# A change to a kernel

A Trainium2 kernel in raw Bass. Each change is traced through the code before it is run; then its result is given, and at the end why.

## The inputs

From the reference program:

~~~python
kernel_name = 'mk_gnn_preln_d4_gnn_r8_56a604'
~~~

The reference program's inputs, by name, type and shape:

~~~text
x: float32 [384, 512]
src: int32 [12672]
dst: int32 [12672]
edge_attr_128: float32 [12672, 128]
edge_type_2: int32 [12672]
L0_gnn_Wq: float32 [512, 512]
L0_gnn_Wk: float32 [512, 512]
L0_gnn_Wv: float32 [512, 512]
L0_gnn_bq: float32 [512]
L0_gnn_bk: float32 [512]
L0_gnn_bv: float32 [512]
L1_gnn_basis1: float32 [30, 512, 512]
L1_gnn_att1: float32 [2, 30]
L1_gnn_gate_w1: float32 [2, 512, 1]
L1_gnn_root1: float32 [512, 512]
L1_gnn_bias1: float32 [512]
L1_gnn_basis2: float32 [30, 512, 512]
L1_gnn_att2: float32 [2, 30]
L1_gnn_gate_w2: float32 [2, 512, 1]
L1_gnn_root2: float32 [512, 512]
L1_gnn_bias2: float32 [512]
L2_gnn_W1: float32 [512, 1024]
L2_gnn_att_src1: float32 [8, 128]
L2_gnn_att_dst1: float32 [8, 128]
L2_gnn_b1: float32 [1024]
L2_gnn_W2: float32 [1024, 512]
L2_gnn_att_src2: float32 [8, 64]
L2_gnn_att_dst2: float32 [8, 64]
L2_gnn_b2: float32 [512]
L3_gnn_W1: float32 [512, 640]
L3_gnn_b1: float32 [512]
L3_gnn_W2: float32 [512, 512]
L3_gnn_b2: float32 [512]
L3_gnn_W_ih: float32 [1536, 512]
L3_gnn_W_hh: float32 [1536, 512]
L3_gnn_b_ih: float32 [1536]
L3_gnn_b_hh: float32 [1536]
L3_gnn_gamma: float32 [512]
L3_gnn_beta: float32 [512]
L3_gnn_run_mean: float32 [512]
L3_gnn_run_var: float32 [512]
~~~

## The kernel

This version passes the check below. Parts that the changes do not touch are left out, as marked.

~~~python
from contextlib import ExitStack
import concourse.bass as bass
import concourse.mybir as mybir
from concourse.alu_op_type import AluOpType as ALU
ACT = mybir.ActivationFunctionType
AX_X = mybir.AxisListType.X
F32 = mybir.dt.float32
F32R = mybir.dt.float32r
BF16 = mybir.dt.bfloat16
F16 = mybir.dt.float16
I32 = mybir.dt.int32
P = 128
N = 384
NT = N // P
F = 512
FC = F // P
E = 12672
ET = E // P
ED = 128
HEADS = 8
D0 = F // HEADS
BASES = 30
REL = 2
# ... lines 24 to 28 left out
HALF = F // 2
SLOT = 2048
GR = 64
PJ = BASES // 2
PM = 3
TB = PJ // PM
PB = HALF // GR * TB
PS, DS = 4, 4
# ... lines 37 to 43 left out
LB = 9
WIN = 128
LW = 27
STEP = 105
PAD = 12
LAG = 3
EA = 6
XR, AHEAD = 6, 3
# ... lines 52 to 57 stand in the diff
    return [m for m in range(NB) if P * t - SLACK < per * (m + 1) and P * (t + 1) + SLACK > per * m]
VISITS = [(t, m) for t in range(ET) for m in blocks_of(t)]
FIRST = [min(v for v, (t, b) in enumerate(VISITS) if b == m) for m in range(NB)]
LAST = [max(v for v, (t, b) in enumerate(VISITS) if b == m) for m in range(NB)]
PLAIN = [sum(1 for u in range(v + 1) if u not in LAST) for v in range(len(VISITS))]
UPTO = [max(v for v, (u, b) in enumerate(VISITS) if u == t) + 1 for t in range(ET)]
def build(nc, a, out):
    with ExitStack() as ctx:
        def sb(name, shape, dt=F32):
            return ctx.enter_context(nc.sbuf_tensor(name, shape, dt))
        def sem(name):
            return ctx.enter_context(nc.semaphore(name))
# ... lines 70 to 76 stand in the diff
            return w_mix[l][:, (r * FC + c) * F:(r * FC + c + 1) * F]
        with nc.sbuf_tensor("node_head", [P, 7168], F32), nc.sbuf_tensor("gxr", [P, 2, NT, F], F32R) as gxr:
            gx_hi, gx_lo = gxr[:, 0], gxr[:, 1]
        node = sb("node", [P, 10752])
# ... lines 81 to 86 stand in the diff
        yT = node[:, 4096:7168].rearrange("p (g n) -> p g n", g=REL * FC)
        oh = node[:, 8576:10304].bitcast(BF16)
        oh_s = oh[:, 0:SR * N].rearrange("p (k n) -> p k n", k=SR)
        oh_d = oh[:, SR * N:SR * N + VR * 2 * BW].rearrange("p (k e n) -> p k e n", k=VR, e=2)
        x = sb("x", [P, NT, F])
        h = sb("h", [P, NT, F])
        hT = sb("hT", [P, FC, N])
        att = h[:, :, 0:N]
# ... lines 95 to 100 left out
        dst_f = sb("dst_f", [P, ET])
        dstw_f = sb("dstw_f", [P, ET])
# ... lines 103 to 105 left out
        mixc = sb("mixc", [P, 2, BASES, REL])
        pairc = sb("pairc", [P, 2, PJ, REL])
# ... lines 108 to 119 left out
        hsum = sb("hsum", [P, FC])
# ... lines 121 to 124 left out
        ga_w = [mixm[:, 18432:22528].rearrange("p (c n) -> p c n", c=FC),
                mixm[:, 0:4096].rearrange("p (c n) -> p c n", c=2 * FC)]
        ga_wT = [mixm[:, 14336:18432].rearrange("p (j n) -> p j n", j=HEADS),
                 mixm[:, 4096:8192].rearrange("p (j n) -> p j n", j=FC)]
        ga_b = mixm[:, 8192:9728]
        C = [C1, C2]
        hx = [node[:, 0:NT * HEADS * (c + 1)].rearrange("p (t h n) -> p t h n", t=NT, h=HEADS) for c in C]
        o_ga = [node[:, 3096:6168].rearrange("p (t n) -> p t n", t=NT),
                node[:, 1560:3096].rearrange("p (t n) -> p t n", t=NT)]
        oT = node[:, 6168:9240].rearrange("p (c n) -> p c n", c=2 * FC)
        far = node[:, 9240:10392].rearrange("p (t n) -> p t n", t=NT)
        wa = [sb("wa0", [P, FC, 40]), sb("wa1", [P, 2 * FC, 40])]
        ga_a1 = sb("ga_a1", [P, FC, 40])
        waT = [mixm[0:40, 13696:14208], mixm[0:40, 14336:15360]]
        aT = mixm[0:40, 13696:14080]
        pick = sb("pick", [48, HEADS], F32R)
        pick2 = sb("pick2", [48, 2, HEADS])
        acols = sb("acols", [P, NT, 40])
        rfull = sb("rfull", [P, NT, 2, HEADS])
        rcols = sb("rcols", [P, NT, 2, 32], F32R)
        far_max = sb("far_max", [P, NT, HEADS])
        far_m = sb("far_m", [P, NT, HEADS])
        as02 = sb("as02", [P, NT, HEADS])
        den = sb("den", [P, 2, NT])
# ... lines 149 to 155 stand in the diff
        w1b = sb("w1b", [P, F])
        b_hh = rows[:].rearrange("p a n -> p (a n)")
        b_ih = mixm[:, 8192:9728]
        b1 = mixm[:, 9728:10240]
        agg = mixm[:, 0:1536].rearrange("p (t n) -> p t n", t=NT)
        aggT = mixm[:, 1536:3072].rearrange("p (c n) -> p c n", c=FC)
        ls_exp = mixm[:, 4096:5632].rearrange("p (t n) -> p t n", t=NT)
        mT = mixm[:, 4096:5632].rearrange("p (c n) -> p c n", c=FC)
        bn_rows = mixm[:, 5632:6656].rearrange("p (a n) -> p a n", a=2)
        gh = node[:, 0:4608].rearrange("p (t n) -> p t n", t=NT)
        got = [node[:, 4608:9216].rearrange("p (q n) -> p q n", q=LB),
               mixm[:, 18432:23040].rearrange("p (q n) -> p q n", q=LB)]
        ea = [node[:, 9216:10368].rearrange("p (m n) -> p m n", m=LB // LC),
              mixm[:, 24576:25728].rearrange("p (m n) -> p m n", m=LB // LC)]
        tmp = node[:, 4608:9216].rearrange("p (q n) -> p q n", q=LB)
        pre = [mixm[:, o:o + F] for o in (1536, 2048, 2560, 3584, 6656, 7168)]
        idx = sb("idx", [P, ET], I32)
        bn = sb("bn", [P, 5, FC])
        bn_ve = sb("bn_ve", [P, FC])
        bn_y0 = sb("bn_y0", [P, FC])
        bn_y1 = sb("bn_y1", [P, FC])
        bn_s = sb("bn_s", [P, 2, FC])
        with nc.sbuf_tensor("early", [P, 1472], F32) as early:
            src_f, v_f, typ0, start_f, lo_f, hi_f = (early[:, ET * n:ET * (n + 1)] for n in range(6))
            edge_i = early[:, 6 * ET:9 * ET].bitcast(I32).rearrange("p (e n) -> p e n", e=3)
            keys = early[:, 9 * ET:9 * ET + N].bitcast(F16).rearrange("p (e n) -> p e n", e=2)
            v7 = early[:, 9 * ET + N:9 * ET + N + NT * D0].rearrange("p (t n) -> p t n", t=NT)
        aT_both = sb("aT_both", [40, N], F32R)
        aT_hi, aT_lo = aT_both[0:HEADS, :], aT_both[32:32 + HEADS, :]
        rT = sb("rT", [48, N], F32R)
        rest = sb("rest", [P, 704])
        ga_a = [rest[:, 0:320].rearrange("p (j n) -> p j n", j=HEADS), ga_a1]
        with nc.sbuf_tensor("mats", [P, 4, NT, N], F32) as mats:
            cnt, cntT = mats[:, 0], mats[:, 1]
        with nc.sbuf_tensor("mats_head", [P, 2, NT, N], F32), nc.sbuf_tensor("counts", [P, 2, NT, N], F32R) as counts:
            c0T, c1T = counts[:, 0], counts[:, 1]
        m_hi = sb("m_hi", [P, 3, F], F32R)
        m_lo = sb("m_lo", [P, 3, F], F32R)
        oh_r = sb("oh_r", [P, 3, N], F32R)
        ex = [mats[:, 1 + k] for k in range(3)]
        ex += [mixm[:, 10240 + k * NT * N:10240 + (k + 1) * NT * N].rearrange("p (t n) -> p t n", t=NT)
               for k in range(XR - 3)]
        zs = mixm[:, 3072:3584]
        sq = [at.rearrange("p (e n) -> p e n", e=3) for at in (mixm[:, 7680:8064], node[:, 10368:10752])]
        oh_w = oh_r[:].rearrange("p k (e n) -> p k e n", e=3)
        nodes_dram = nc.dram_tensor("nodes_scratch", (N, F), F32, kind="Internal").ap()
# ... lines 202 to 208 stand in the diff
        out_cnt = sem("out_cnt")
        out_mm = sem("out_mm")
        out_set = sem("out_set")
        sums_ok = sem("sums_ok")
        ident_ok = sem("ident_ok")
        v_step = sem("v_step")
        s_step = sem("s_step")
# ... lines 216 to 221 left out
        hT_v = sem("hT_v")
        hT_s = sem("hT_s")
        hsum_ok = sem("hsum_ok")
# ... lines 225 to 242 left out
        o7_mm = sem("o7_mm")
        gate_mm = sem("gate_mm")
        gate_ok = sem("gate_ok")
        gx_hi_ok = sem("gx_hi_ok")
# ... lines 247 to 252 left out
        p_used = sem("p_used")
# ... lines 254 to 259 left out
        ld_gaa = sem("ld_gaa")
# ... lines 261 to 265 left out
        ld_ea = [[sem(f"ld_ea{e}_{m}") for m in range(LB // LC)] for e in range(2)]
        ld_got = [[sem(f"ld_got{e}_{m}") for m in range(LB // LC)] for e in range(2)]
# ... lines 268 to 298 left out
        bn_ok = sem("bn_ok")
# ... lines 300 to 303 left out
        gh_mm = sem("gh_mm")
# ... lines 305 to 328 left out
        bank = [ps[:, b, :] for b in range(8)]
        def bank3(b, w):
            return bank[b][:, 0:NT * w].rearrange("p (t n) -> p t n", t=NT)
        def cols(t):
            return slice(t * P, (t + 1) * P)
# ... lines 334 to 338 left out
        mean = node[:, 5888:5888 + F - D0]
# ... lines 340 to 344 left out
        GB = [2, 3, 1, 2, 3, 1, 2, 3, 1]
        NB3 = [7, 0, 1]
        HALVES = [slice(0, HALF), slice(HALF, F)]
        GK = [(2 + k) % 8 for k in range(12)]
        GI = {(t, e): 3 * t + e + 1 + (e == 2 and t == NT - 1) for t in range(NT) for e in range(3)}
        GP = [(t, c) for t in range(NT) for c in (HALVES if t == NT - 1 else [slice(0, F)])]
        block = ctx.enter_context(nc.Block())
        @block.sync
        def _(sp):
# ... lines 354 to 369 stand in the diff
            sp.dma_start(rows[:, 1:3], a["rows"][1:3].partition_broadcast(P)).then_inc(ld_l1, 16)
            for b in range(PS, 10):
                load_p(b)
            sp.dma_start(roots, a["roots"]).then_inc(ld_l1, 16)
            for b in range(10, 2 * PB):
                load_p(b)
            sp.wait_ge(rg_mm, NT)
            sp.dma_start(idx[:], a["edge"][:, 0, :]).then_inc(ld_idx, 16)
            for g in range(2):
                sp.dma_start(ga_a[g][:, :, :], a["ga_a"][:, HEADS * g:HEADS * g + HEADS // (g + 1)]).then_inc(ld_gaa, 16)
            sp.dma_start(ga_wT[0], a["ga_w1T"]).then_inc(ld_gaT[0], 16)
            sp.dma_start(w1b[:], a["w1b"]).then_inc(ld_l3, 16)
            sp.dma_start(bn[:], a["bn"]).then_inc(ld_gaa, 16)
            sp.wait_ge(p_used, 2 * PB)
            sp.dma_start(ga_w[0], a["ga_w1"]).then_inc(ld_ga[0], 16)
            sp.dma_start(ga_b, a["ga_b"].partition_broadcast(P)).then_inc(ld_gab, 16)
            sp.dma_start(b1, a["b1"].partition_broadcast(P)).then_inc(ld_l3, 16)
            sp.wait_ge(mix_done, 4 * BASES + 2 * LU)
            sp.dma_start(ga_wT[1], a["ga_w2T"]).then_inc(ld_gaT[1], 16)
            sp.dma_start(ga_w[1], a["ga_w2"]).then_inc(ld_ga[1], 16)
            sp.wait_ge(rg_mm, 2 * NT)
            sp.dma_start(w1a, a["w1a"]).then_inc(ld_l3, 16)
            sp.wait_ge(x2_ok, NT)
            sp.dma_start(b_hh, a["b_hh"].partition_broadcast(P)).then_inc(ld_l3, 16)
            sp.wait_ge(hx_mm, 2 * NT)
            sp.dma_start(w_hh, a["w_hh"]).then_inc(ld_l3, 16)
            sp.dma_start(w2, a["w2"]).then_inc(ld_ih, 16)
            def edges(i):
                e = i % 2
                for m in range(LB // LC):
                    if i >= 2:
                        sp.wait_ge(sum_ok, (i - 2) * LB + LC * m + LC)
                    at = i * (LB // LC) + m
# ... lines 403 to 408 left out
            sp.dma_start(b_ih, a["b_ih"].partition_broadcast(P)).then_inc(ld_b3, 16)
# ... lines 410 to 412 left out
            for i in range(1, ET // LB):
# ... lines 414 to 419 left out
        def _(pool):
# ... lines 421 to 424 left out
            for f, end in ((lo_f, 0), (hi_f, 1)):
                t = 0
                while t < ET:
                    edge = min(blocks_of(t)) if end == 0 else max(blocks_of(t)) + 1
                    u = t
                    while u < ET and edge == (min(blocks_of(u)) if end == 0 else max(blocks_of(u)) + 1):
# ... lines 431 to 433 left out
            for w in range(0, ET, LW):
                nc.gpsimd.memset(start_f[:, w:min(w + LW, ET)], float(STEP * (w // LW) - PAD))
            nc.gpsimd.iota(pidx[:], [[0, 1]], base=0, channel_multiplier=1,
                           allow_small_or_imprecise_dtypes=True).then_inc(consts, 1)
            def load_d(k):
                if k >= DS:
                    pool.wait_ge(mix_done, 4 * (k - DS) + 4)
                pool.dma_start(ring_d[:, k % DS, :], a["basis_d"][k]).then_inc(ld_d[k % DS], 16)
            def spread_out(l):
                for j in range(PJ):
# ... lines 444 to 446 left out
                    if j % PM == PM - 1:
# ... lines 448 to 452 left out
            pool.dma_start(rows[:, 0], a["rows"][0].partition_broadcast(P)).then_inc(ld_row0, 16)
            pool.wait_ge(ld_l0, 32)
            for k in range(DS):
                load_d(k)
            spread_out(1)
            for k in range(DS, 2 * DB):
                load_d(k)
            for n in range(2 * HEADS):
                pool.wait_ge(exg_ok, n + 1)
                hd = n % HEADS
                nc.gpsimd.tensor_tensor(ex[hd % XR], ex[hd % XR], cnt, ALU.mult).then_inc(pg_ok, 1)
            pool.wait_ge(pn_st, 16)
# ... lines 465 to 470 stand in the diff
                        out=got[e][:, q, :], out_offset=None, in_=nodes_dram,
# ... lines 472 to 480 stand in the diff
            def ln_act(s, before=None):
                act.wait_ge(ln_var, s + 1)
                nc.scalar.activation(lnv[:], ve[:], ACT.Ln).then_inc(s_step, 1)
                act.wait_ge(s_step, (s if before is None else before) + 1)
                nc.scalar.activation(y0[:], lnv[:], ACT.Exp, scale=-0.5).then_inc(ln_y, 1)
                act.wait_ge(ln_scale, s + 1)
                for t in (0, 2):
                    nc.scalar.activation(h[:, t, :], x[:, t, :], ACT.Relu, bias=nbias[:, t:t + 1],
                                         scale=rstd[:, t:t + 1]).then_inc(h_ok, 1)
            def hT_act(s):
                for c in (1, 3):
                    act.wait_ge(hT_mm, FC * s + c + 1)
                    nc.scalar.copy(hT[:, c, :], bank[HB[s][c]][:, 0:N]).then_inc(hT_s, 1)
            def rows_out(n):
                act.wait_ge(p_used, TB * (n + 1))
                l, q = divmod(n, HALF // 64)
# ... lines 497 to 614 left out
            for e in range(2):
                act.wait_ge(bnr_mm, e + 1)
                nc.scalar.copy(bn_rows[:, e, :], bank[(7, 0)[e]]).then_inc(bn_ok, 1)
# ... lines 618 to 626 left out
            def window_out(w):
                act.wait_ge(scat, min((w + 1) * LW, ET))
# ... lines 629 to 648 left out
            def upper_all():
                for q in range(LB):
                    upper(0, 0, q, True)
                with act.Fori(0, ET // LB // 2) as j:
                    for e in (1, 0):
                        for q in range(LB):
                            upper(j * (2 * LB) + (2 - e) * LB, e, q, False)
            def upper_windows():
# ... lines 657 to 660 left out
                for t in range(ET):
                    if t and t % 3 == 0 and 2 <= t // 3 + 1 < ET // 3:
# ... lines 663 to 665 left out
                    upper(t - t % LB, t // LB % 2, t % LB, t < LB)
                    if t + 6 < ET:
                        square(t + 6)
                window_out((ET - 1) // LW)
# ... lines 670 to 698 left out
        def _(dve):
# ... lines 700 to 704 left out
            def ln_vec(s, fill=(), ready=None):
                for t in range(NT):
                    if ready is not None:
# ... lines 708 to 728 left out
            def hT_vec(s):
                for c in (0, 2):
                    dve.wait_ge(hT_mm, FC * s + c + 1)
                    nc.vector.tensor_copy(hT[:, c, :], bank[HB[s][c]][:, 0:N]).then_inc(hT_v, 1)
            flat = mixc[:].rearrange("p l b r -> p (l b) r")
            def mix(u, rels=range(REL)):
                layer, b = divmod(u, BASES)
                k = u // 2
                dve.wait_ge(ld_d[k % DS], 16 * (k // DS + 1))
                basis = ring_d[:, k % DS, (u % 2) * REL * F:(u % 2 + 1) * REL * F]
# ... lines 739 to 747 left out
            def mix_last():
                done = 2 * (2 * BASES - LU)
                for c in range(2):
                    for u in range(2 * BASES - LU, 2 * BASES):
                        k = u // 2
                        dve.wait_ge(ld_d[k % DS], 16 * (k // DS + 1))
                        for r in range(REL):
                            acc = w_rows(1, r, 2 + c)
                            basis = ring_d[:, k % DS, ((u % 2) * REL + c) * F:((u % 2) * REL + c + 1) * F]
# ... lines 757 to 783 left out
            link(nc.vector.memset(hsum[:], 0.0))
# ... lines 785 to 792 left out
            link(nc.vector.scalar_tensor_tensor(out=typ0[:], in0=dstw_f[:], scalar=float(WIN - 1), in1=typ0[:],
                                                op0=ALU.is_gt, op1=ALU.add))
            link(nc.vector.tensor_tensor(typ0[:], typ0[:], lo_f[:], ALU.add))
            nc.vector.reduce_sum(outside[:], typ0[:], AX_X).then_inc(out_cnt, 1)
            dve.wait_ge(ld_x, 16)
            ln_vec(0)
            dve.wait_ge(out_mm, 1)
# ... lines 800 to 809 stand in the diff
                nc.vector.tensor_scalar(oh_d[:, k], keys[:, :, BW * m:BW * (m + 1)], v_f[:, at], None,
                                        ALU.is_equal).then_inc(oh_ok, 1)
            def visited(v):
                if v in LAST:
                    dve.wait_ge(blk_mm, LAST.index(v) + 1)
# ... lines 815 to 820 stand in the diff
                            dve.wait_ge(oh_used, m * ET + q - EB + 1)
                        make_s(q, slice(q, q + 1))
                        make_d(q, m, slice(q, q + 1))
                    with dve.Fori(1, ET // EB) as i:
                        for q in range(EB):
                            dve.wait_ge(oh_used, i * EB + (m * ET + q - EB + 1))
                            make_s(q, bass.ds(i * EB + q, 1))
                            make_d(q, m, bass.ds(i * EB + q, 1))
                dve.wait_ge(ld_mixc, 16)
# ... lines 830 to 835 stand in the diff
                            visited(UPTO[t - SR] - 1)
                        make_s(t % SR, slice(t, t + 1))
                    if v >= VR:
                        visited(v - VR)
                    make_d(v % VR, m, slice(t, t + 1))
                    if v + 1 == UPTO[t] and t in HALF_AT:
                        half = HALF_AT.index(t)
                        if half == 0:
                            dve.wait_ge(ld_mixc, 16)
# ... lines 845 to 862 left out
            for t in range(NT):
# ... lines 864 to 867 left out
                link(nc.vector.reduce_max(smax[:, t:t + 1], att[:, t, :], AX_X))
# ... lines 869 to 877 left out
            dve.wait_ge(o7_mm, 1)
# ... lines 879 to 885 left out
            hT_vec(1)
# ... lines 887 to 902 left out
            hT_vec(2)
# ... lines 904 to 909 left out
            gated(1, 1)
            for u in range(46, 2 * BASES - LU):
                mix(u)
            mix_last()
            dve.wait_ge(yT_mm, 2 * REL * FC)
            for t in range(NT):
                nc.vector.tensor_tensor(cnt[:, t, cols(t)], cnt[:, t, cols(t)], ident[:], ALU.add)
                ins = nc.vector.tensor_tensor(cntT[:, t, cols(t)], cntT[:, t, cols(t)], ident[:], ALU.add)
            link(ins)
            nc.vector.tensor_scalar(far, cntT, 0.5, FAR, ALU.is_lt, ALU.mult)
            nc.vector.memset(aT_both[:].bitcast(F32), 0.0)
            nc.vector.memset(hx[0][:, :, :, C1], 1.0).then_inc(set_ok, 1)
            def add_second(t):
                dve.wait_ge(rg_mm, NT + t + 1)
                nc.vector.tensor_tensor(x[:, t, :], x[:, t, :], bank[OB[t]], ALU.add).then_inc(x2_ok, 1)
                dve.wait_ge(x2_ok, t + 1)
            ln_vec(2, ready=add_second)
            hT_vec(3)
            dve.wait_ge(ld_gaa, 48)
            nc.vector.tensor_scalar(bn_ve[:], bn[:, 3, :], BN_EPS, None, ALU.add).then_inc(bn_var, 1)
# ... lines 930 to 1013 left out
            nc.vector.tensor_tensor(bn_s[:, 1, :], bn[:, 1, :], bn_y1[:], ALU.subtract).then_inc(bn_ok, 1)
# ... lines 1015 to 1018 left out
            hT_vec(4)
            link(nc.vector.reduce_max(smax[:], o_ga[1], AX_X))
# ... lines 1021 to 1031 left out
            def lower(base, e, q):
                dve.wait_ge(hi_ok, base + (q + 1))
                nc.vector.scalar_tensor_tensor(out=m_lo[:, q % 3, :], in0=got[e if q >= 0 else 1 - e][:, q % LB, :],
                                               scalar=0.0, in1=m_hi[:, q % 3, :].bitcast(F32), op0=ALU.max,
                                               op1=ALU.subtract).then_inc(lo_ok, 1)
            def messages(base, n, e, first, width):
                for q in range(LB):
# ... lines 1039 to 1046 left out
                                                ALU.is_equal)
                    if q >= first:
                        lower(base, e, q - 1)
            def nodes(early):
                dve.wait_ge(ld_l3, 80)
                for t in range(NT):
                    dve.wait_ge(pn_mm, t + 1)
                    nc.vector.tensor_tensor(agg[:, t, :], bank[NB3[t]], b1, ALU.add).then_inc(pn_ok, 1)
# ... lines 1055 to 1061 stand in the diff
                        link(ins)
                    if n == 2:
                        dve.wait_ge(bn_ok, 3)
                        for j in range(NT):
                            ins = nc.vector.tensor_tensor(h[:, j, :], h[:, j, :], bn_rows[:, 0, :], ALU.mult)
                        link(ins)
                    if n == 3:
                        dve.wait_ge(ls_sum, 1)
                        link(nc.vector.tensor_tensor(lsum[:], smax[:], lsum[:], ALU.add))
                        for j in range(NT):
                            ins = nc.vector.tensor_scalar(x[:, j, :], x[:, j, :], lsum[:, j:j + 1], None, ALU.subtract)
                        link(ins)
                    if n == 4:
                        for j in range(NT):
                            ins = nc.vector.tensor_tensor(x[:, j, :], x[:, j, :], bn_rows[:, 1, :], ALU.add)
                        link(ins)
                    if n in (5, 6):
                        for q in range(3 * n - 15, 3 * n - 12):
                            early_sum(q)
                    if n == 7:
                        for q in range(EA, LB):
                            edge_sum(0, 16, 0, q)
                    if n == NT * 3 - 1:
                        for q in range(early):
                            lower(0, 0, q)
                    dve.wait_ge(gh_mm, n + 1)
                    nc.vector.tensor_tensor(gh[:, t, gate_ * F:(gate_ + 1) * F], bank[GB[n]],
                                            b_hh[:, gate_ * F:(gate_ + 1) * F], ALU.add).then_inc(gh_ok, 1)
            at_branch = steps[0]
            with dve.If(strays > 0):
                nodes(0)
                messages(0, 16, 0, 1, N)
                with dve.Fori(0, ET // LB // 2) as j:
                    for e in (1, 0):
                        messages(j * (2 * LB) + (2 - e) * LB, j * 16 + 16 * (2 - e), e, 0, N)
            steps[0] = at_branch
            with dve.Else():
                nodes(2)
                for i in range(ET // LB):
                    messages(i * LB, i // 2 * 16 + 16, i % 2, 3 if i == 0 else 0, WIN)
            lower(ET - LB, 0, LB - 1)
# ... lines 1103 to 1156 left out
        def _(pe):
            def chain(o, pairs, first=True, last=True):
                for n, (l, r) in enumerate(pairs):
                    ins = nc.tensor.matmul(o, l, r, start=first and n == 0, stop=last and n == len(pairs) - 1)
                return ins
            def transpose_h(s, ready):
                for t in range(NT):
                    ready(t)
                    for c in range(FC):
                        ins = nc.tensor.transpose(bank[HB[s][c]][:, cols(t)], h[:, t, cols(c)], ident[:])
# ... lines 1167 to 1176 left out
            def attention_vectors(count):
                for g, half, j, b in folds[:count]:
                    if j == 0:
                        pe.wait_ge(ld_gaT[g], 16)
                        pe.wait_ge(ld_gaa, 48)
                    ins = nc.tensor.matmul(bank[b][0:40, :], ga_a[g][:, j, :], ga_wT[g][:, j, half * F:(half + 1) * F],
# ... lines 1183 to 1185 left out
                del folds[:count]
            def fold(g, b):
                pe.wait_ge(av_ok, 2 * g + 1)
                for c in range(FC * (g + 1)):
                    ins = nc.tensor.transpose(bank[b][:, 40 * c:40 * (c + 1)], waT[g][:, cols(c)], ident[0:40, 0:40])
                ins.then_inc(wa_mm, 1)
            def mix_rows(b):
                n = b // TB
                if b % PB < TB:
# ... lines 1195 to 1205 stand in the diff
                pe.wait_ge(hT_s, 2 * (l + 2))
                pe.wait_ge(ld_l1, 48)
                for t in range(NT):
                    ins = chain(bank3(4, REL)[:, t, :], [(hT[:, c, cols(t)], gw[:, l, c, :]) for c in range(FC)])
                ins.then_inc(gate_mm, 1)
                def from_root(t):
                    chain(bank[OB[t]], [(hT[:, c, cols(t)], roots[:, l, c, :]) for c in range(FC)], last=False)
# ... lines 1213 to 1215 left out
                for r in range(REL):
                    cT = (c0T, c1T)[r]
                    pe.wait_ge(gx_ok, NT * (REL * l + r + 1))
                    for c in range(FC):
# ... lines 1220 to 1222 left out
                        chain(bank[YB[g]][:, 0:N], [(gx_[:, j, cols(c)], cT[:, j, :])
# ... lines 1224 to 1227 left out
                for b in fill:
                    mix_rows(b)
                pe.wait_ge(yT_ok, REL * FC * (l + 1))
                def products(c, last=False):
                    for t in range(NT):
                        ins = chain(bank[OB[t]], [(yT[:, r * FC + c, cols(t)], w_rows(l, r, c)) for r in range(REL)],
# ... lines 1234 to 1247 left out
            mix_rows(0)
# ... lines 1249 to 1251 left out
            mix_rows(1)
            pe.wait_ge(hT_v, 2)
            pe.wait_ge(hT_s, 2)
            pe.wait_ge(ld_l0, 32)
            chain(bank[0][:, 0:N], [(wqkv[:, c, 0:2 * D0], hT[:, c, :]) for c in range(FC)]).then_inc(l0_mm, 1)
            mix_rows(2)
            def values():
                for t in range(NT):
                    ins = chain(bank3(2, D0)[:, t, :], [(hT[:, c, cols(t)], wqkv[:, c, 2 * D0:3 * D0])
                                                        for c in range(FC)])
                ins.then_inc(l0_mm, 1)
            def mean_value():
                pe.wait_ge(hsum_ok, 1)
                pe.wait_ge(ld_wvm, 16)
                chain(bank[3][:, 0:F - D0], [(hsum[:, c:c + 1].to_broadcast([P, P]), wvm[:, c, :])
# ... lines 1267 to 1272 left out
            def count(s, k, m, first, last):
                for_s, for_d = oh_s[:, s, :], oh_d[:, k].rearrange("p e n -> p (e n)")
                return nc.tensor.matmul(bank[4 + m % 2][:, 0:N], for_d, for_s, start=first, stop=last)
            with pe.If(strays > 0):
# ... lines 1277 to 1279 left out
                for m in range(NB):
                    for b in early_rows.get(m, ()):
                        mix_rows(b)
# ... lines 1283 to 1285 left out
                    with pe.Fori(0, ET // EB) as i:
                        for q in range(EB):
                            pe.wait_ge(oh_ok, i * EB + (m * ET + q + 1))
                            count(q, q, m, False, False).then_inc(oh_used, 1)
                    zeros([4 + m % 2], False).then_inc(blk_mm, 1)
            with pe.Else():
                for v, (t, m) in enumerate(VISITS):
                    if v == FIRST[m] and m >= 2:
                        pe.wait_ge(blk_cp, 2 * (m - 1))
                    pe.wait_ge(oh_ok, v + 1)
                    ins = count(t % SR, v % VR, m, v == FIRST[m], v == LAST[m])
                    ins.then_inc(blk_mm if v == LAST[m] else oh_used, 1)
                    if v + 1 == UPTO[t] and t == 1:
                        values()
                    if v + 1 == UPTO[t] and t == 8:
# ... lines 1301 to 1310 stand in the diff
                    ins = nc.tensor.transpose(bank[t][:, cols(k)], cntT[:, k, cols(t)], ident[:])
                    if k == NT - 1:
                        ins.then_inc(cnt_mm, 1)
# ... lines 1314 to 1326 stand in the diff
            ins.then_inc(o7_mm, 1)
            chain(bank[5][:, 0:N], [(ones[:], cnt[:, t, :]) for t in range(NT)]).then_inc(deg_mm, 1)
            for b in range(16, 19):
                mix_rows(b)
            transpose_h(1, normalised(1))
            mix_rows(19)
            relational(0, range(20, 31))
            mix_rows(31)
            mix_rows(32)
            transpose_h(2, lambda t: pe.wait_ge(h2_ok, t + 1))
            mix_rows(33)
            relational(1, range(34, 40))
            attention_vectors(HEADS)
            def attention(g):
                nh, kc, inT = C[g], FC * (g + 1), (oT if g else hT)
                done = g * HEADS
                pe.wait_ge(wa_ok, g + 1)
                chain(bank[4][0:40, 0:N], [(wa[g][:, c, :], inT[:, c, :]) for c in range(kc)]).then_inc(aT_mm, 1)
# ... lines 1345 to 1347 left out
                for t in range(NT):
                    ins = nc.tensor.transpose(bank3(5, 40)[:, t, :], aT[:, cols(t)], ident[0:40, 0:40])
# ... lines 1350 to 1357 left out
                def project(count):
                    for n, c in steps[:count]:
# ... lines 1360 to 1362 left out
                        ins = nc.tensor.matmul(bank[b][:, 0:w], inT[:, c, cols(t)],
# ... lines 1364 to 1367 left out
                    del steps[:count]
# ... lines 1369 to 1381 left out
                for t in range(NT):
                    ins = nc.tensor.transpose(bank[4][0:64, cols(t)],
# ... lines 1384 to 1402 left out
                for hd in range(HEADS):
# ... lines 1404 to 1416 left out
                    for j in range(NT):
                        ins = chain(o[:, j, :], [(ex[hd % XR][:, t, cols(j)], hx[g][:, t, hd, :])
                                                 for t in range(NT)])
                    ins.then_inc(pv_mm, 1)
                    if g == 1 and HEADS // 2 <= hd < HEADS // 2 + EA // 2:
                        for q in range(2 * hd - HEADS, 2 * hd - HEADS + 2):
# ... lines 1423 to 1426 left out
                            nc.tensor.matmul(bank[2 + q % 2], ea[0][:, q // LC, cols(q % LC)], w1b[:], start=True,
# ... lines 1428 to 1431 left out
            pe.wait_ge(hT_v, 2 * 4)
            pe.wait_ge(hT_s, 2 * 4)
# ... lines 1434 to 1436 left out
            for c in range(2 * FC):
                if c == 2 * FC - 1:
                    pe.wait_ge(wa_ok, 2)
                for t in range(NT):
                    ins = nc.tensor.transpose(bank[c][:, cols(t)], o_ga[0][:, t, cols(c)], ident[:])
# ... lines 1442 to 1446 left out
            pe.wait_ge(bn_ok, 1)
            for e in range(2):
                if e:
                    pe.wait_ge(pv_used, 2 * HEADS - 1)
                for c in range(FC):
                    ins = nc.tensor.matmul(bank[(7, 0)[e]][:, cols(c)], bn_s[:, e, c:c + 1].to_broadcast([P, P]),
                                           ident[:], start=True, stop=True)
                ins.then_inc(bnr_mm, 1)
            def edge_part(base, n, e, q, first):
# ... lines 1456 to 1459 left out
                nc.tensor.matmul(bank[4 + q % 3], ea[e][:, q // LC, cols(q % LC)], w1b[:], start=True, stop=True
                                 ).then_inc(pre_mm, 1)
            for q in range(EA, LB):
                edge_part(0, 16, 0, q, True)
            pe.wait_ge(bn_ok, 3)
            transpose_h(4, normalised(3))
            pe.wait_ge(hT_v, 2 * 5)
            pe.wait_ge(hT_s, 2 * 5)
            pe.wait_ge(ld_l3, 80)
# ... lines 1469 to 1480 stand in the diff
                for c in range(FC):
                    for m in (m_hi, m_lo):
                        ins = nc.tensor.matmul(bank[c][:, PAD:PAD + N], m[:, q % 3, cols(c)], oh_r[:, q % 3, :],
                                               start=False, stop=False)
                ins.then_inc(scat, 1)
            def scatter(t):
                if t and t % LW == 0:
# ... lines 1488 to 1491 left out
                for m in (m_hi, m_lo):
                    ins = nc.tensor.matmul(bank[7], oh_w[:, t // 3 % 3, t % 3, :], m[:, t % 3, :],
                                           start=m is m_hi and t % LW == 0,
                                           stop=m is m_lo and (t % LW == LW - 1 or t == ET - 1))
                ins.then_inc(scat, 1)
            def sums_all():
                for q in range(LAG, LB):
                    scatter_all(0, q - LAG)
                with pe.Fori(0, ET // LB // 2) as j:
                    for e in (1, 0):
                        for q in range(LB):
                            edge_part(j * (2 * LB) + (2 - e) * LB, j * 16 + 16 * (2 - e), e, q, False)
                            scatter_all(j * (2 * LB) + (2 - e) * LB, q - LAG)
                for q in range(LB - LAG, LB):
                    scatter_all(ET - LB, q)
            def sums_windows():
                def add_window(w):
                    pe.wait_ge(z_ok, w + 1)
                    final = w == (ET - 1) // LW
                    for c in range(FC):
                        ins = nc.tensor.matmul(bank[c][:, w * STEP:w * STEP + WIN], zs[:, cols(c)], ident[:],
# ... lines 1513 to 1517 left out
                for t in range(LAG, ET):
                    if t >= LB:
                        edge_part(t - t % LB, t // LB // 2 * 16 + 16, t // LB % 2, t % LB, False)
# ... lines 1521 to 1523 left out
                for t in range(ET - LAG, ET):
                    scatter(t)
                add_window((ET - 1) // LW)
# ... lines 1527 to 1537 left out
            for c in range(FC):
                for k in range(FC):
                    if c == 0:
                        pe.wait_ge((aggT_v, aggT_s)[k % 2], k // 2 + 1)
                    ins = nc.tensor.matmul(bank[4 + c][:, 0:N], w2[:, k, cols(c)], aggT[:, k, :], start=k == 0,
                                           stop=k == FC - 1)
                ins.then_inc(mT_mm, 1)
            def gate_sum(k, t, e, cs):
# ... lines 1546 to 1548 left out
                for c in range(FC):
                    if k == 1:
                        pe.wait_ge(mT_ok, c + 1)
                    ins = nc.tensor.matmul(bank[GK[k]][:, cs], mT[:, c, cols(t)],
# ... lines 1553 to 1560 left out
def kernel(**inputs):
# ... lines 1562 to 1564 left out
    def get(name):
        return np.asarray(inputs[name])
    def chunks(w):
        return w.reshape(-1, P, w.shape[1]).transpose(1, 0, 2)
    def by_rows(basis):
        return basis.reshape(TB, PM, 2, HALF // GR, GR, F).transpose(3, 0, 2, 4, 1, 5).reshape(PB, P, PM * F)
    def by_pairs(basis):
        return basis.reshape(DB, 2, 2, P, F).transpose(0, 3, 1, 2, 4).reshape(DB, P, SLOT)
    basis = [get("L1_gnn_basis1"), get("L1_gnn_basis2")]
    att = np.stack([get("L1_gnn_att1"), get("L1_gnn_att2")]).reshape(2, REL, PJ, 2)
    fold_in = np.zeros((P, HEADS + FC, 40), np.float32)
    for e, n in enumerate(("src", "dst")):
        one, two = get(f"L2_gnn_att_{n}1"), get(f"L2_gnn_att_{n}2")
# ... lines 1578 to 1580 left out
    lay = {
        "x": chunks(get("x")),
        "edge": np.stack([get(n).reshape(ET, P).T for n in ("src", "dst", "edge_type_2")], axis=1),
        "wqkv": chunks(np.concatenate([get(f"L0_gnn_W{n}")[:, F - D0:] for n in "qkv"], axis=1)),
        "bqk": np.concatenate([get("L0_gnn_bq")[F - D0:], get("L0_gnn_bk")[F - D0:]])[:, None],
        "wvm": chunks(get("L0_gnn_Wv")[:, :F - D0]),
        "rows": np.stack([get("L0_gnn_bv"), get("L1_gnn_bias1"), get("L1_gnn_bias2")]),
        "mixc": np.stack([get("L1_gnn_att1").T, get("L1_gnn_att2").T]),
        "gw": np.stack([get(f"L1_gnn_gate_w{l}")[:, :, 0].reshape(REL, FC, P).transpose(2, 1, 0) for l in (1, 2)], axis=1),
        "roots": np.stack([chunks(get("L1_gnn_root1")), chunks(get("L1_gnn_root2"))], axis=1),
        "pairc": np.repeat(att.transpose(3, 0, 2, 1), GR, axis=0),
        "basis_p": np.concatenate([by_rows(b[:, :HALF]) for b in basis]),
        "basis_d": np.concatenate([by_pairs(b[:, HALF:]) for b in basis]),
        "ga_w1": chunks(get("L2_gnn_W1")),
        "ga_w1T": chunks(get("L2_gnn_W1").T),
        "ga_w2": chunks(get("L2_gnn_W2")),
        "ga_w2T": chunks(get("L2_gnn_W2").T),
        "ga_a": fold_in,
        "ga_b": np.concatenate([get("L2_gnn_b1"), get("L2_gnn_b2")]),
        "edge_attr": get("edge_attr_128").T.reshape(ED, ET // LC, LC * P),
        "w1a": chunks(get("L3_gnn_W1").T[:F]),
        "w1b": get("L3_gnn_W1").T[F:],
# ... lines 1603 to 1609 stand in the diff
    }
    nc = bacc.Bacc("TRN2", target_bir_lowering=False, num_devices=1)
    arrays, aps = {}, {}
    for name, v in lay.items():
        v = np.ascontiguousarray(v)
        arrays[f"{name}_dram"] = v
        aps[name] = nc.dram_tensor(f"{name}_dram", v.shape, mybir.dt.from_np(v.dtype), kind="ExternalInput").ap()
    out = nc.dram_tensor("out_dram", (N, F), F32, kind="ExternalOutput").ap()
# ... lines 1618 to 1620 left out
~~~

## The check

Each version is built for the chip and then run in the instruction-level simulator with its race detector on. The run must end, and the outputs must be finite and agree with the reference within bounds. A version can fail by a data race, a semaphore race, a deadlock, NaN or inf, wrong values, a read of memory that it has not written, or a refusal by the build. The simulator fills memory that was never written with NaN and refuses most reads of bytes that still belong to an earlier tile.

## Change 1, to the kernel above

~~~diff
--- before.py
+++ after.py
@@ -52,6 +52,10 @@
 LC = 3
 LU = 6
 AT = 4
+FR = 18
+P_AT = [b % PS if b < FR else (b - FR + FR % PS) % (PS + 2) for b in range(2 * PB)]
+P_NTH = [P_AT[:b].count(P_AT[b]) for b in range(2 * PB)]
+P_PREV = [max([u for u in range(b) if P_AT[u] == P_AT[b]], default=None) for b in range(2 * PB)]
 HALF_AT = [34 + 8 * n for n in range(AT * REL)]
 def blocks_of(t):
     per = E // NB
@@ -70,7 +74,7 @@
         ps = ctx.enter_context(nc.psum_tensor("ps", [P, 8, 512], F32))
         mixm = sb("mixm", [P, 26624])
         ring_d = mixm[:, 0:DS * SLOT].rearrange("p (k n) -> p k n", k=DS)
-        ring_p = mixm[:, DS * SLOT:DS * SLOT + PS * PM * F].rearrange("p (k n) -> p k n", k=PS)
+        ring_p = [mixm[:, DS * SLOT + k * PM * F:DS * SLOT + (k + 1) * PM * F] for k in range(PS)]
         spread = mixm[:, 18432:18432 + 2 * PJ * REL * GR].rearrange("p (l j r n) -> p l j r n", l=2, j=PJ, r=REL)
         w_mix = [mixm[:, o:o + 4096] for o in (14336, 22528)]
         def w_rows(l, r, c):
@@ -81,6 +85,7 @@
         roots = node[:, 0:4096].rearrange("p (l c n) -> p l c n", l=2, c=FC)
         wvm = node[:, 4096:5888].rearrange("p (c n) -> p c n", c=FC)
         wqkv = node[:, 5888:6656].rearrange("p (c n) -> p c n", c=FC)
+        ring_p += [node[:, o:o + PM * F] for o in (7168, 8704)]
         attT = node[:, 6656:7808].rearrange("p (t n) -> p t n", t=NT)
         qT = node[0:D0, 7808:8192]
         kT = node[0:D0, 8192:8576]
@@ -149,7 +154,7 @@
         rec = sb("rec", [P, 2, NT])
         lsum = sb("lsum", [P, NT])
         lmax = sb("lmax", [P, NT])
-        w_hh = mixm[:, 18432:24576].rearrange("p (c n) -> p c n", c=FC)
+        w_hh = mixm[:, 18432:24576].rearrange("p (g c n) -> p g c n", g=3, c=FC)
         w1a = mixm[:, 24576:26624].rearrange("p (c n) -> p c n", c=FC)
         w_ih = mixm[:, 10240:16384].rearrange("p (c n) -> p c n", c=FC)
         w2 = mixm[:, 16384:18432].rearrange("p (c n) -> p c n", c=FC)
@@ -202,7 +207,7 @@
         ld_x, ld_edge, ld_l0, ld_mixc, ld_l1 = (sem(f"ld_{n}") for n in ("x", "edge", "l0", "mixc", "l1"))
         ld_wvm, ld_row0 = sem("ld_wvm"), sem("ld_row0")
         ld_sp = sem("ld_sp")
-        ld_p = [sem(f"ld_p{k}") for k in range(PS)]
+        ld_p = [sem(f"ld_p{k}") for k in range(PS + 2)]
         ld_d = [sem(f"ld_d{k}") for k in range(DS)]
         out_sem = sem("out_sem")
         consts = sem("consts")
@@ -354,16 +359,18 @@
             sp.dma_start(edge_i[:], a["edge"]).then_inc(ld_edge, 16)
             sp.dma_start(x[:], a["x"]).then_inc(ld_x, 16)
             sp.dma_start(pairc[:], a["pairc"]).then_inc(ld_sp, 16)
-            sp.dma_start(mixc[:], a["mixc"].partition_broadcast(P)).then_inc(ld_mixc, 16)
             def load_p(b):
-                if b >= PS:
-                    sp.wait_ge(p_used, b - PS + 1)
-                sp.dma_start(ring_p[:, b % PS, :], a["basis_p"][b]).then_inc(ld_p[b % PS], 16)
+                if P_PREV[b] is not None:
+                    sp.wait_ge(p_used, P_PREV[b] + 1)
+                elif b >= PS:
+                    sp.wait_ge(o7_mm, 1)
+                sp.dma_start(ring_p[P_AT[b]], a["basis_p"][b]).then_inc(ld_p[P_AT[b]], 16)
             load_p(0)
             sp.dma_start(wqkv, a["wqkv"]).then_inc(ld_l0, 16)
             sp.dma_start(bqk[:], a["bqk"]).then_inc(ld_l0, 16)
             load_p(1)
             sp.dma_start(wvm, a["wvm"]).then_inc(ld_wvm, 16)
+            sp.dma_start(mixc[:], a["mixc"].partition_broadcast(P)).then_inc(ld_mixc, 16)
             for b in range(2, PS):
                 load_p(b)
             sp.dma_start(gw[:], a["gw"]).then_inc(ld_l1, 16)
@@ -465,6 +472,8 @@
             def gathers(i):
                 e = i % 2
                 for q in range(LB):
+                    if i == 1 and q % FC == 0:
+                        pool.wait_ge(gh_mm, NT * (q // FC + 1))
                     if i >= 2:
                         pool.wait_ge(lo_ok, (i - 2) * LB + q + 1)
                     nc.gpsimd.indirect_dma_start(
@@ -472,9 +481,7 @@
                         in_offset=bass.IndirectOffsetOnAxis(ap=idx[:, i * LB + q:i * LB + q + 1], axis=0)
                     ).then_inc(ld_got[e][q // LC], 16)
             pool.wait_ge(ld_idx, 16)
-            gathers(0)
-            pool.wait_ge(gh_mm, NT * 3)
-            for i in range(1, ET // LB):
+            for i in range(ET // LB):
                 gathers(i)
         @block.scalar
         def _(act):
@@ -800,10 +807,11 @@
             nc.vector.tensor_copy(outside_i[:], bank[5][:, 511:512]).then_inc(out_set, 1)
             dve.wait_ge(out_set, 1)
             strays = dve.value_load(outside_i[0:1, 0:1])
-            hT_vec(0)
-            dve.wait_ge(hT_v, 2)
-            dve.wait_ge(hT_s, 2)
-            nc.vector.reduce_sum(hsum[:], hT[:], AX_X).then_inc(hsum_ok, 1)
+            def normalised_rows():
+                hT_vec(0)
+                dve.wait_ge(hT_v, 2)
+                dve.wait_ge(hT_s, 2)
+                nc.vector.reduce_sum(hsum[:], hT[:], AX_X).then_inc(hsum_ok, 1)
             def make_s(k, at):
                 nc.vector.tensor_scalar(oh_s[:, k, :], keys[:, 0, :], src_f[:, at], None, ALU.is_equal)
             def make_d(k, m, at):
@@ -815,6 +823,7 @@
                 else:
                     dve.wait_ge(oh_used, PLAIN[v])
             with dve.If(strays > 0):
+                normalised_rows()
                 for m in range(NB):
                     for q in range(EB):
                         if m:
@@ -830,6 +839,7 @@
                 for u in range(AT):
                     mix(u)
             with dve.Else():
+                normalised_rows()
                 for v, (t, m) in enumerate(VISITS):
                     if m == blocks_of(t)[0]:
                         if t >= SR:
@@ -1055,7 +1065,7 @@
                 dve.wait_ge(ld_b3, 16)
                 link(nc.vector.tensor_tensor(b_hh[:, 0:2 * F], b_hh[:, 0:2 * F], b_ih[:, 0:2 * F], ALU.add))
                 for n in range(NT * 3):
-                    t, gate_ = divmod(n, 3)
+                    gate_, t = divmod(n, NT)
                     if n == 1:
                         for j in range(NT):
                             ins = nc.vector.tensor_tensor(x[:, j, :], x[:, j, :], h[:, j, :], ALU.add)
@@ -1195,11 +1205,11 @@
                     pe.wait_ge(sp_ok, b // PB * TB + b % TB + 1)
                 if b % TB == 0 and n >= 2:
                     pe.wait_ge(w_cp, REL * (n - 1))
-                pe.wait_ge(ld_p[b % PS], 16 * (b // PS + 1))
+                pe.wait_ge(ld_p[P_AT[b]], 16 * (P_NTH[b] + 1))
                 for m in range(PM):
                     j = b % TB * PM + m
                     ins = nc.tensor.matmul(bank[6 + n % 2], spread[:, b // PB, j].rearrange("p r n -> p (r n)"),
-                                           ring_p[:, b % PS, m * F:(m + 1) * F], start=j == 0, stop=j == PJ - 1)
+                                           ring_p[P_AT[b]][:, m * F:(m + 1) * F], start=j == 0, stop=j == PJ - 1)
                 ins.then_inc(p_used, 1)
             def relational(l, fill):
                 pe.wait_ge(hT_v, 2 * (l + 2))
@@ -1301,10 +1311,10 @@
                         mean_value()
                     if v + 1 == UPTO[t] and t >= 16 and t % 8 == 0 and t < 96:
                         mix_rows(t // 8 + 1)
+            mix_rows(13)
             pe.wait_ge(qk_ok, 2)
             pe.wait_ge(mean_ok, 1)
             pe.wait_ge(v_ok, 1)
-            mix_rows(13)
             for k in range(NT):
                 pe.wait_ge(cntT_ok, k + 1)
                 for t in range(NT):
@@ -1314,13 +1324,13 @@
                 pe.wait_ge(blk_cp, (4, 10, 12)[k])
                 nc.tensor.matmul(bank[3 + k][:, 0:N], qT[:, cols(k)], kT, start=True, stop=True).then_inc(sc_mm, 1)
             mix_rows(14)
+            mix_rows(15)
             pe.wait_ge(cnt_ok, NT)
             pe.wait_ge(ex_ok, NT)
             for j in range(NT):
                 for t in range(NT):
                     ins = nc.tensor.transpose(bank[j][:, cols(t)], att[:, t, cols(j)], ident[:])
                 ins.then_inc(attT_mm, 1)
-            mix_rows(15)
             pe.wait_ge(attT_ok, NT)
             for t in range(NT):
                 ins = chain(bank3(4, D0)[:, t, :], [(attT[:, j, cols(t)], v7[:, j, :]) for j in range(NT)])
@@ -1469,12 +1479,12 @@
             for t in range(NT):
                 chain(bank[NB3[t]], [(hT[:, c, cols(t)], w1a[:, c, :]) for c in range(FC)]).then_inc(pn_mm, 1)
             for n in range(NT * 3):
-                t, gate_ = divmod(n, 3)
+                gate_, t = divmod(n, NT)
                 if n == 2:
                     pe.wait_ge(pn_ok, NT)
                 if n >= 3:
                     pe.wait_ge(gh_ok, n - 2)
-                chain(bank[GB[n]], [(hT[:, c, cols(t)], w_hh[:, c, gate_ * F:(gate_ + 1) * F])
+                chain(bank[GB[n]], [(hT[:, c, cols(t)], w_hh[:, gate_, c, :])
                                     for c in range(FC)]).then_inc(gh_mm, 1)
             def scatter_all(base, q):
                 pe.wait_ge(lo_ok, base + (q + 1))
@@ -1603,7 +1613,7 @@
         "b1": get("L3_gnn_b1"),
         "w2": chunks(get("L3_gnn_W2").T),
         "w_ih": chunks(get("L3_gnn_W_ih").T),
-        "w_hh": chunks(get("L3_gnn_W_hh").T),
+        "w_hh": chunks(get("L3_gnn_W_hh").T).reshape(P, FC, 3, F).transpose(0, 2, 1, 3),
         "b_ih": get("L3_gnn_b_ih"),
         "b_hh": get("L3_gnn_b_hh"),
         "bn": np.stack([get(f"L3_gnn_{n}").reshape(FC, P).T for n in ("gamma", "beta", "run_mean", "run_var", "b2")], axis=1),
~~~

### Trace

**Step 1. Hunks in order.**
1. `FR`, `P_AT`, `P_NTH`, `P_PREV`: slot maps for the 40 basis loads.
2. `ring_p` becomes a list of four `mixm` slices.
3. Two more slots, `node[:, 7168:8704]` and `node[:, 8704:10240]`.
4. `w_hh` viewed as `p g c n`.
5. `ld_p` has six semaphores.
6. `load_p` waits by `P_PREV` or on `o7_mm`; the `mixc` load moves later.
7. `gathers(1)` waits on `gh_mm` in thirds.
8. The loop over `gathers` starts at 0.
9. `hT_vec(0)`, its waits and the `hsum` reduction become `normalised_rows()`, called in both branches.
10. DVE `nodes`: `gate_, t = divmod(n, NT)`.
11. PE `mix_rows`: new semaphore index, count and operand.
12. `mix_rows(13)` and `mix_rows(15)` move earlier.
13. PE `gh` loop and `w_hh` index; host layout of `w_hh`.

**Step 2. Slot maps.** TB = 15/3 = 5, PB = 256/64·5 = 20, so b runs 0..39. For b = 0..17 the slot is b % 4: 14→2, 15→3, 16→0, 17→1. From 18, slot = (b−18+2) % 6: 18→2, 19→3, 20→4, 21→5, 22→0, 23→1, 24→2, 26→4, 39→5. `P_PREV`: 4→0, 18→14, 19→15, 20 and 21→None, 22→16, 26→20. `P_NTH[20]` = 0, so PE waits `ld_p[4]` at 16; `P_NTH[26]` = 1, so 32. The reload of a slot waits for `p_used` of its last reader plus one, and `mix_rows` runs in ascending b. Each reload is ordered after its reader, so no two loads of one semaphore are in flight together. The counts agree.

**Step 3. Can SP block for ever?** `load_p(20)` takes the branch `elif b >= PS: sp.wait_ge(o7_mm, 1)`. PE reaches `ins.then_inc(o7_mm, 1)` having run `mix_rows` only up to 15; loads 0..19 stand before that wait and need `p_used` up to 16. The `roots` and `rows` loads are also earlier on SP. No cycle arises here.

**Step 4. Who else owns bytes 7168..10240 of `node`?** Views printed: `attT` 6656:7808, `qT` 7808:8192, `kT` 8192:8576, `oh` 8576:10304, all from attention and counting. Is `oh` done at `o7_mm`? The counting matmuls precede it on PE, and matmuls finish in program order, as the Trainium skill states for TensorE. `qT`, `kT` and `attT` are read by earlier matmuls too. Those close on the `o7_mm` wait. `yT` is 4096:7168, which stops just short.

One more name is above `node`:
`with nc.sbuf_tensor("node_head", [P, 7168], F32), nc.sbuf_tensor("gxr", [P, 2, NT, F], F32R) as gxr:`
The block ends before `node = sb("node", [P, 10752])`. Both temporaries are released, so `node` starts where `node_head` started. `gxr` therefore begins at word 7168 of `node` and is 2·3·512 = 3072 words long, ending at 10240. `gx_hi = gxr[:, 0]` is 7168:8704 and `gx_lo = gxr[:, 1]` is 8704:10240. The name `node_head`, and the end of `yT` at 7168, fit this reading. The two new slots are exactly `gx_hi` and `gx_lo`.

**Step 5. Is `gx` live when the slots are?** PE in `relational(l, fill)`: `pe.wait_ge(gx_ok, NT * (REL * l + r + 1))`, then `chain(bank[YB[g]][:, 0:N], [(gx_[:, j, cols(c)], cT[:, j, :])`. The `gx` values depend on `gate_mm`, whose matmuls read `hT` after `hT_v` and `hT_s` reach 2·(l+2); for l = 0 that is the second normalisation, `transpose_h(1, ...)`, which PE issues after `o7_mm`. So layer 0's `gx` is written after `o7_mm`, and PE reads it before `for b in fill: mix_rows(b)`, starting with b = 20.

Load 20 is issued by SP once load 19 has gone (`p_used` 16, which is `mix_rows(15)`, before `o7_mm`) and `o7_mm` is 1. Nothing in `load_p` waits on `gx_ok`, `yT_mm` or any reader of `gx`. So from `o7_mm` on, a DMA of 128×1536 words into 7168:8704 runs against the writes of `gx_hi`, and load 21 against `gx_lo`. The writing lines of `gx` are left out and unchanged by the diff. Could they wait for the slots to be free? Slot 4 is read by `mix_rows(20)`, which PE issues after PE's own waits for `gx_ok`; a writer that waited for `p_used` 21 would deadlock. So no order can protect both uses. If the DMA lands first, the `gx_hi` write destroys the basis block; if it lands afterwards, it destroys `gx_hi` before or during PE's reads.

Later trip: load 26 waits for `p_used` 21, while loads 32, 33, 38 and 39 follow; `gated(1, 1)` writes layer 1's `gx` while those slots still serve `mix_rows(32)`, `mix_rows(33)` and `relational(1, range(34, 40))`. The same collision recurs.

**Step 6. `w_hh` and gathers.** Destination `[P, 3, FC, F]`; the host does `reshape(P, FC, 3, F).transpose(0, 2, 1, 3)`, which matches `w_hh[:, gate_, c, :]`. Gate g occupies 2048 words at 18432 + 2048g. `got[1]` rows q = 0..3 cover gate 0, needing `gh_mm` 3; q = 4..7 need 6; q = 8 needs 9. The new loop runs gate-major, so `gh_mm` 3 means gate 0 is finished. The waits close it. DVE and PE use the same `divmod(n, NT)`, and `bank[GB[n]]` reuse stays under `gh_ok` n−2.

**Step 7. Moved work.** `normalised_rows()` runs in whichever branch is taken, so `hsum_ok` still reaches 1 and `hT_v` 2. `mixc` still raises `ld_mixc` to 16 before its DVE readers. `mix_rows(15)` needs `w_cp` 4, set by `rows_out(0)` and `rows_out(1)`; their positions on ScalarE are left out, so this cannot be decided. `mix_rows(13)` is not a group start and needs no `w_cp`.

**Step 8. Weighing.** The one firm finding is the overlap of ring slots 4 and 5 with `gx_hi` and `gx_lo`, met on every schedule at loads 20 and 21. With the race detector on, the unordered DMA write against the engine write or the matmul read should be reported ahead of the wrong values it would also cause. The unseen place of `rows_out` is a lesser doubt. The forecast is a data race.

Verdict before the run: it fails with a data race (chance of passing: 6 in 100).

### Result

The version failed with a data race.

~~~text
RaceCondition: Single-core race (core 0)
WRITE(gxr) without proper synchronization with prior op WRITE(node) that updates ld_p4 to 16, but this WRITE only waited on ld_p4 >= 0. The prior op is SDMA packets on HWDGE queue of SP (qSPDynamicHW) engines 0,1,2,3,4,5,6,7,8,9,10,11,12,13,14,15 (#30 on engine 0).
Prior Instruction I-99 :  SP DMACopy wait:S[o7_mm]>=1 out=[dt.float32@node_set+7168:[[10752, 128], [1, 1536]]] in=[dt.float32@basis_p_dram_set+3932160:[[1536, 128], [1, 1536]]] queue=qSPDynamicHW mode=Copy oob_is_err=True cce_op=AluOpType.bypass single_packet=False ant_dge_precooked=True  update:S[ld_p4]+=16
Current Instruction I-868 : ACT Activation wait:S[gate_ok]>=1 out=[dt.float32r@gxr_set:[[3072, 128], [1, 512]]] in=[dt.float32@h_set:[[1536, 128], [1, 512]], 0, dt.float32@gate_set:[[6, 128], [1, 1]], 0] func=ActivationFunctionType.Identity  update:S[gx_hi_ok]++1
~~~

## Trying a fix

Step 5 found it: DMA `I-99`, the load of block 20 into slot 4, waits only for `o7_mm`, and ACT's `I-868` writes the same words as `gxr` after `gate_ok` 1. Slots 4 and 5 may serve only blocks 20 to 33, between the two uses of `gx`.

~~~diff
--- before.py
+++ after.py
@@ -55,4 +55,5 @@
 FR = 18
 P_AT = [b % PS if b < FR else (b - FR + FR % PS) % (PS + 2) for b in range(2 * PB)]
+P_AT[2 * PB - 2:] = [0, 1]
 P_NTH = [P_AT[:b].count(P_AT[b]) for b in range(2 * PB)]
 P_PREV = [max([u for u in range(b) if P_AT[u] == P_AT[b]], default=None) for b in range(2 * PB)]
@@ -364,5 +365,5 @@
                     sp.wait_ge(p_used, P_PREV[b] + 1)
                 elif b >= PS:
-                    sp.wait_ge(o7_mm, 1)
+                    sp.wait_ge(yT_mm, REL * FC)
                 sp.dma_start(ring_p[P_AT[b]], a["basis_p"][b]).then_inc(ld_p[P_AT[b]], 16)
             load_p(0)
~~~

`yT_mm` 8 ends layer 0's reads of `gx`, and PE needs block 20 only afterwards. Blocks 32 and 33 are read before layer 1's `gate_mm`. Blocks 38 and 39 move to slots 0 and 1, clear of layer 1's `gx` and of `far`, which DVE writes after `yT_mm` 16. The unprinted increments of `yT_mm` and wait for `gate_ok` are likely as counted; a later hidden fault is the main doubt. Chance of passing: 85 in 100.

The patched version failed with a data race.

~~~text
RaceCondition: Single-core race (core 0)
WRITE(node) without proper synchronization with prior op READ(node) which is Activation instruction #194, but this WRITE is only synchronized with Activation instructions through #193.
Prior Instruction I-1132 : ACT Activation wait:S[ls_max]>=1 out=[dt.float32@mixm_set+4096:[[26624, 128], [1, 512]], dt.float32@lsum_set:[[3, 128], [1, 1]]] in=[dt.float32@node_set+1560:[[10752, 128], [1, 512]], dt.float32@lmax_set:[[3, 128], [1, 1]], 1, 0] func=ActivationFunctionType.Exp 
Current Instruction I-4139 : DVE TensorTensor wait:S[gh_mm]>=2 out=[dt.float32@node_set+1536:[[10752, 128], [1, 512]]] in=[dt.float32@ps_set+1536:[[4096, 128], [1, 512]], dt.float32@rows_set:[[1536, 128], [1, 512]]] op=AluOpType.add  update:S[gh_ok]++1
~~~

### A second try, on top of the first

The race on `gxr` is gone and another that it hid now shows. `I-4139` is DVE's write of `gh` at `node` word 1536 after `gh_mm` 2. `I-1132` is ACT's Exp, which reads 512 words of `o_ga[1]` from word 1560 and puts its sum into `lsum`. With t-major order, n = 1 and 2 stayed in words 512 to 1536, and t = 1 came at n = 3, behind `dve.wait_ge(ls_sum, 1)`. The change's `gate_, t = divmod(n, NT)` on DVE brings t = 1 to n = 1 and t = 2, from word 3072, to n = 2; `o_ga[1]` ends at 3096. The wait has to precede n = 1's write; this keeps the gate-major order that `gathers(1)` counts on. The increment of `ls_sum` likely follows all three Exps on ACT.

~~~diff
--- before.py
+++ after.py
@@ -1069,4 +1069,5 @@
                     gate_, t = divmod(n, NT)
                     if n == 1:
+                        dve.wait_ge(ls_sum, 1)
                         for j in range(NT):
                             ins = nc.vector.tensor_tensor(x[:, j, :], x[:, j, :], h[:, j, :], ALU.add)
~~~

One wait covers the writes for t = 1 and t = 2, and n = 0 writes only words 0 to 512, below `o_ga[1]`. The wait deadlocks only if ACT needs something from DVE's n = 1 or 2 before `ls_sum`, which the earlier wait at n = 3 allowed; that is unlikely. Left-out readers of `gh` may count `gh_ok` in the old order, which is the larger risk. Chance of passing: 80 in 100.

The patched version passed the check.

The pass confirms that the two changes of the first try and the added wait are enough together; none was tested alone, and the patched version was not run on a chip. It cures both faults. It gives up loading block 20 before layer 0's `yT_mm` 8, and slots 4 and 5 for blocks 38 and 39. The places of the increments of `yT_mm` and `ls_sum` were guessed. The old `ls_sum` wait at n = 3 is now redundant.

"may serve only blocks 20 to 33": block 38 in slot 4 behind `yT_mm` 16 could likely be ordered too (not run).

## Why change 1 failed

Two names for the same bytes need an order in both directions: a load after the last reader of the old data, and the next writer after the last reader of the load. The first message shows that the check compares such names by bytes. Before the change the basis ring lay in `mixm` alone, so the loads never touched `gx`.

The second fault follows the same rule between engines: each write of `gh` has to come after ScalarE's reads of the old bytes under it. The Trainium skill's architecture page states that the engines run in parallel and synchronise only through semaphores. Before the change the order of the loop placed t = 1 and t = 2 behind the `ls_sum` wait.

On a chip the results would be at risk. The skill's DMA page states that landing is known only at the full semaphore count. If the load lands first, `gx` replaces the block before `mix_rows(20)` reads it; if it lands during the `gx` reads, it spoils `gx`. A `gh` write that overtakes the Exp would spoil its input.

The trace in hindsight. The forecast was right. Steps 4 and 5 decided it: the overlay of `gxr` on `node`, and load 20 held by no reader of `gx`.

Three statements in step 5 are false. "it destroys `gx_hi` before or during PE's reads": a load that lands after the last of those reads spoils nothing. "no order can protect both uses": PE runs the fill after layer 0's `gx` reads, and the patched version passes with load 20 waiting on `yT_mm`. "those slots still serve `mix_rows(32)`, `mix_rows(33)`": PE issues both before `relational(1, range(34, 40))` and its gate matmuls, so both likely precede layer 1's `gx`; loads 38 and 39 are the ones that collide.

Step 4's list of owners is short. It leaves out later views such as `far`, `node` 9240:10392. DVE writes `far` after `yT_mm` with no printed wait on `p_used`, so that write likely also met slot 5 while block 39 was in it; the patched version moves that block away.

Step 6 checked the gate-major order against `w_hh`, `got[1]` and the banks, but not the rows of `gh` against `o_ga[1]`. So step 8's "The one firm finding" missed the second fault, which the first one hid.

Step 7 left `w_cp` open because `rows_out` is left out. The patched version keeps `mix_rows(15)` where the change put it, so its pass settles that doubt.

To carry over. When a prefetch ring is given slots inside an existing buffer, list every allocation sharing those bytes, including tensors from `with` blocks closed earlier, and require each load to be ordered after their last reads and writes of those bytes before it, and each later writer after the last reader of the ring slot. When a loop is reordered, check again which writes each wait inside it stood in front of.
